# A change to a kernel

A Trainium2 kernel in raw Bass. Each change is traced through the code before it is run; then its result is given, and at the end why.

## The inputs

From the reference program:

~~~python
kernel_name = 'mk_decoder_postln_d1_seqx_r4_c090d8'
~~~

The reference program's inputs, by name, type and shape:

~~~text
x: float32 [4, 512, 512]
ctx_2048: float32 [4, 64, 512]
L0_attn_Wq: float32 [512, 512]
L0_attn_Wk: float32 [512, 512]
L0_attn_Wv: float32 [512, 512]
L0_attn_Wo: float32 [512, 512]
L0_xattn_ln_w: float32 [512]
L0_xattn_ln_b: float32 [512]
L0_xattn_wq: float32 [2048, 512]
L0_xattn_wq_scale: float32 []
L0_xattn_q_in_scale: float32 [512]
L0_xattn_wqx: float32 [2048, 512]
L0_xattn_wqx_scale: float32 []
L0_xattn_qx_in_scale: float32 [512]
L0_xattn_wk: float32 [1024, 512]
L0_xattn_wk_scale: float32 []
L0_xattn_k_in_scale: float32 [512]
L0_xattn_wv: float32 [1024, 512]
L0_xattn_wv_scale: float32 []
L0_xattn_v_in_scale: float32 [512]
L0_xattn_w_kv_x: float32 [2048, 512]
L0_xattn_qln_w: float32 [128]
L0_xattn_qln_b: float32 [128]
L0_xattn_kln_w: float32 [128]
L0_xattn_kln_b: float32 [128]
L0_xattn_qxln_w: float32 [128]
L0_xattn_qxln_b: float32 [128]
L0_xattn_kxln_w: float32 [128]
L0_xattn_kxln_b: float32 [128]
L0_xattn_wproj: float32 [512, 4096]
L0_xattn_proj_w_scale: float32 []
L0_xattn_proj_in_scale: float32 []
L0_xattn_proj_smooth: float32 [4096]
L0_ffn_w_gate_up: float32 [4096, 512]
L0_ffn_w_down: float32 [512, 2048]
~~~

## The kernel

This version passes the check below. Parts that the changes do not touch are left out, as marked.

~~~python
from contextlib import ExitStack
import concourse.bass as bass
from concourse import mybir
F32 = mybir.dt.float32
F16 = mybir.dt.float16
BF16 = mybir.dt.bfloat16
U16 = mybir.dt.uint16
ALU = mybir.AluOpType
ACT = mybir.ActivationFunctionType
AX = mybir.AxisListType
RADD = bass.bass_isa.ReduceOp.add
RMAX = bass.bass_isa.ReduceOp.max
P = 128
NB = 4
S = 512
D = 512
KT = D // P
ST = S // P
NG = 8
SC = 64
F = 2048
FT = F // P
EPS = 1e-5
FP8_MAX = 448.0
FP8_TINY = 2.0 ** -6
FP8_ROUND = 1.5 * 2.0 ** 4
INT_ROUND = 1.5 * 2.0 ** 23
Q, QX, K, V = range(4)
WPART = ((Q,), (QX,), (K, V))
WCOL = {Q: 0, QX: 256, K: 512, V: 640}
WIDE = {Q: 256, QX: 256, K: P, V: P}
WABS = 1024
NABS1, NABS = 2 * F * D // (P * WABS), 3 * F * D // (P * WABS)
SUMS = {4 * (i // 3) + i % 3 + 1: i for i in range(NABS)}
TURN = {4 * n + st: i for i, (n, st) in enumerate((n, st) for n in range(10, 28) for st in ((1, 3) if n < 16 else (1,)))}
KVPART = ((0,), (1, 2), (3,), ())
class Chain:
    def __init__(self, eng, sem):
        self.eng, self.sem, self.base, self.n = eng, sem, 0, 0
    def do(self, ins):
        ins.then_inc(self.sem, 1)
        self.n += 1
    def sync(self):
        self.eng.wait_ge(self.sem, self.base + self.n)
def build(nc, a, out):
    ctx = ExitStack()
    with ctx:
        def sem(name):
            return ctx.enter_context(nc.semaphore(name))
        def sb(stack, name, shape, dt=F32):
            return stack.enter_context(nc.sbuf_tensor(name, shape, dt))
        bank = [ctx.enter_context(nc.psum_tensor(f"bank{i}", [P, 512], F32)) for i in range(8)]
        S0, S1, T0, T1, OB, P0, P1, MB = bank
        SB_, TB_ = [S0, S1], [T0, T1]
        MBh = MB[:, :].bitcast(BF16)
        x1 = sb(ctx, "x1", [P, NB * ST, D])
        identf = sb(ctx, "identf", [P, P])
        identb = sb(ctx, "identb", [P, P], BF16)
        lnc = sb(ctx, "lnc", [P, 2, KT])
        insc = sb(ctx, "insc", [P, 4, KT])
        rinsc = sb(ctx, "rinsc", [P, 4, KT])
        rowsc = sb(ctx, "rowsc", [P, 2, 4, KT])
        srel = sb(ctx, "srel", [P, 4, KT])
        smax = sb(ctx, "smax", [P, 4])
        smaxp = sb(ctx, "smaxp", [P, 4])
        rsmax = sb(ctx, "rsmax", [P, 4])
        hln = sb(ctx, "hln", [P, 8])
        hlq = sb(ctx, "hlq", [P, 4])
        scal = sb(ctx, "scal", [P, 6])
        gain = sb(ctx, "gain", [P, 7])
        gain2 = sb(ctx, "gain2", [P, 7])
        geps = sb(ctx, "geps", [P, 7])
        vgain = sb(ctx, "vgain", [P, 1])
        pscale = sb(ctx, "pscale", [P, 1])
        smT = sb(ctx, "smT", [P, NG, 4])
        rsT = sb(ctx, "rsT", [P, NG, 4])
        cst = sb(ctx, "cst", [P, 6, 8])
        CPOW = cst[:, 4, 0:7]
        asum = sb(ctx, "asum", [P, NABS])
        asum2 = sb(ctx, "asum2", [P, 2])
        asum3 = sb(ctx, "asum3", [P, 2])
        wsc = sb(ctx, "wsc", [P, 2])
        winv = sb(ctx, "winv", [P, 2])
        bnB = sb(ctx, "bnB", [P, 7, 6])
        mvB = sb(ctx, "mvB", [P, 7, 2])
        pad = sb(ctx, "pad", [P, 1])
        gvar = sb(ctx, "gvar", [P, 7])
        rdev = sb(ctx, "rdev", [P, 7])
        mv = sb(ctx, "mv", [P, ST, 2])
        bnA = sb(ctx, "bnA", [P, ST, 6])
        vE = sb(ctx, "vE", [P, ST])
        rstd = sb(ctx, "rstd", [P, ST])
        yb = sb(ctx, "yb", [P, 2, D], BF16)
        terms = sb(ctx, "terms", [P, 4, D], BF16)
        ymag, yck, ysum = terms[:, 0, :], terms[:, 1:3, :], terms[:, 3, :]
        scr_gu = nc.dram_tensor("tern_gu", (P, KT, 2 * F), BF16, kind="Internal").ap()
        scr_dn = nc.dram_tensor("tern_dn", (P, FT, D), BF16, kind="Internal").ap()
        stageAB = ExitStack()
        XQ = sb(stageAB, "XQ", [P, NB, 4, KT, S], BF16)
        stA = ExitStack()
        Wq, Wk, Wv, Wo = (sb(stA, f"W{c}", [P, KT, D]) for c in "qkvo")
        xT = sb(stA, "xT", [P, 2, KT, S])
        qm = sb(stA, "qm", [P, ST, D])
        kA = sb(stA, "kA", [P, ST, D])
        vT = sb(stA, "vT", [P, KT, S])
        pA = sb(stA, "pA", [P, KT, D])
        xn = sb(stA, "xn", [P, ST, D])
        mxA = sb(stA, "mxA", [P, KT])
        suA = sb(stA, "suA", [P, KT])
        riA = sb(stA, "riA", [P, KT])
        stA.close()
        stB = ExitStack()
        wst = sb(stB, "wst", [P, 2, KT, 256])
        wqs = sb(stB, "wqs", [P, 2, 2, KT, 512], F16)
        whk = sb(stB, "whk", [P, KT, 256], F16)
        wlk = sb(stB, "wlk", [P, KT, 256], F16)
        wpst = sb(stB, "wpst", [P, 4, D])
        wp = sb(stB, "wp", [P, 4, D], BF16)
        wkx = sb(stB, "wkx", [P, KT, 256])
        cT = sb(stB, "cT", [P, KT, NB * SC])
        raw = sb(stB, "raw", [P, D])
        nq = sb(stB, "nq", [P, 2, D])
        KV = sb(stB, "KV", [P, 2, ST, 256])
        kn = sb(stB, "kn", [P, ST, P])
        kxr = sb(stB, "kxr", [P, P])
        VB = sb(stB, "VB", [P, 4, 256])
        kxn = sb(stB, "kxn", [P, P])
        qT = sb(stB, "qT", [P, 4, S])
        kT = sb(stB, "kT", [P, S])
        kxT = sb(stB, "kxT", [P, P])
# ... lines 131 to 187 left out
        TT = NB * NG
        wt = wa[:, 0:WABS // 2].bitcast(BF16)
        def split_weights(g, c, k):
            if c in (K, V):
                lo = WCOL[c] - WCOL[K]
                return whk[:, k, lo:lo + P], wlk[:, k, lo:lo + P]
            lo = WCOL[c]
            return wqs[:, g % 2, 0, k, lo:lo + 256], wqs[:, g % 2, 1, k, lo:lo + 256]
        def staged(part, c, k):
            lo = WCOL[c] - WCOL[WPART[part % 3][0]]
            return wst[:, part % 2, k, lo:lo + WIDE[c]]
        def ktile(ap):
            return ap.rearrange("(k p) n -> p k n", p=P)
        @block.sync
        def _(sp):
            def load_xT(b, slot):
                sp.dma_start(xT[:, slot], a["xT"][b].rearrange("(k p) n -> p k n", p=P)).then_inc(xt_loaded[slot], 16)
            load_xT(0, 0)
            sp.dma_start(Wq[:], ktile(a["Wq"])).then_inc(s["w_loadedq"], 16)
            sp.dma_start(Wk[:], ktile(a["Wk"])).then_inc(s["w_loadedk"], 16)
            sp.dma_start(Wv[:], ktile(a["Wv"])).then_inc(s["w_loadedv"], 16)
            for dst, name in ((lnc[:], "lnc"), (insc[:], "insc"), (hln[:], "hln"), (scal[:], "scal"), (smT[:].rearrange("p g c -> p (g c)"), "smooth")):
                sp.dma_start(dst, a[name]).then_inc(s["small_loaded"], 16)
            sp.dma_start(Wo[:], ktile(a["Wo"])).then_inc(s["w_loadedo"], 16)
            for b in range(NB):
                sp.dma_start(x1[:, b * ST:(b + 1) * ST], a["x"][b].rearrange("(t p) n -> p t n", p=P)).then_inc(s["x_loaded"], 16)
            load_xT(1, 1)
            for b in range(2, NB):
                sp.wait_ge(s["vA_made"], ST * (b - 1))
                load_xT(b, b % 2)
            sp.wait_ge(s["yA_made"], ST * NB)
            sp.dma_start(cT[:], ktile(a["ctxT"])).then_inc(s["ctx_loaded"], 16)
            def load_proj(part):
                if part >= 2:
                    sp.wait_ge(s["wl_ready"], 2 * (part - 1))
                lo = WCOL[WPART[part % 3][0]]
                sp.dma_start(wst[:, part % 2], ktile(a["wcat"][part // 3])[:, :, lo:lo + 256]).then_inc(wst_loaded[part % 2], 16)
            def load_context(g):
                if g:
                    sp.wait_ge(s["kvx_made"], 2 * g)
                sp.dma_start(wkx[:], a["wkvx"][g].rearrange("(k p) n -> p k n", p=P)).then_inc(s["wkx_loaded"], 16)
            def load_out(g):
                if g:
                    sp.wait_ge(s["wp_ready"], g)
                sp.dma_start(wpst[:], a["wproj"][g].rearrange("(k p) n -> p k n", p=P)).then_inc(s["wpst_loaded"], 16)
            def copy_vx(u):
                even, odd = (2 * u) % 4, (2 * u + 1) % 4
                sp.wait_ge(s["kvx_out"], u + 1)
                sp.dma_start(VB[SC:P, even, P:2 * P], VB[0:SC, even, 0:P]).then_inc(s["vx_copied"], 16)
                sp.dma_start(VB[0:SC, odd, 0:P], VB[SC:P, odd, P:2 * P]).then_inc(s["vx_copied"], 16)
            abs1 = a["wgu"].rearrange("(n r) (c w) -> n (r c) w", n=NABS1, w=WABS)
            abs2 = a["wdn"].rearrange("(n q r) w -> n q (r w)", n=NABS - NABS1, q=P)
            def load_abs(n):
                if n:
                    sp.wait_ge(s["abs_made"], n)
                sp.dma_start(wa[:], abs1[n] if n < NABS1 else abs2[n - NABS1]).then_inc(s["abs_loaded"], 16)
            gu_cols = ktile(a["wgu"])
            dn_cols = ktile(a["wdn"])
            def piece(gu, dn, i):
                if i < NABS1:
                    return gu[:, i // 4, (i % 4) * WABS:(i % 4 + 1) * WABS]
                return dn[:, 2 * (i - NABS1):2 * (i - NABS1) + 2, :]
            def load_tern(i):
                if i:
                    sp.wait_ge(s["tern_stored"], 16 * i)
                else:
                    sp.wait_ge(s["abs_made"], NABS)
                dst = wa[:] if i < NABS1 else wa[:].rearrange("p (k n) -> p k n", k=2)
                sp.dma_start(dst, piece(gu_cols, dn_cols, i)).then_inc(s["tern_read"], 16)
            def store_tern(i):
                sp.wait_ge(s["tern_made"], i + 1)
                src = wt[:] if i < NABS1 else wt[:].rearrange("p (k n) -> p k n", k=2)
                sp.dma_start(piece(scr_gu, scr_dn, i), src).then_inc(s["tern_stored"], 16)
            def fetch_tern(i):
                if i == 0:
                    sp.wait_ge(s["tern_stored"], 16 * NABS)
                sp.wait_ge(s["proj_q_made"], 4 * (TT - 3 + i))
                sp.wait_ge(s["proj_kv_made"], 3 * (TT - 3 + i))
                if i < 2:
                    sp.dma_start(wgu[:, 2 * i:2 * i + 2, :], scr_gu[:, 2 * i:2 * i + 2, :]).then_inc(tern_loaded[i], 16)
                else:
                    sp.dma_start(wdn[:], scr_dn).then_inc(tern_loaded[i], 16)
            load_proj(0)
            load_proj(1)
            load_context(0)
            load_proj(2)
            load_out(0)
            copy_vx(0)
            sp.wait_ge(s["xq_ready"], KT * NB)
            load_abs(0)
            load_proj(3)
            load_proj(4)
            for n in range(TT):
                g, b = n // NB, n % NB
                if b % 2 and n + 1 < TT:
                    copy_vx((n + 1) // 2)
                if b == 0 and g + 1 < NG:
                    load_out(g + 1)
                if b == 1 and g + 1 < NG:
                    load_context(g + 1)
                if TT - 4 <= n < TT - 1:
                    fetch_tern(n - (TT - 4))
                for T in range(4 * n, 4 * n + 4):
                    if T in SUMS:
                        if SUMS[T] + 1 < NABS:
                            load_abs(SUMS[T] + 1)
                        else:
                            load_tern(0)
                    if T in TURN:
                        store_tern(TURN[T])
                        if TURN[T] + 1 < NABS:
                            load_tern(TURN[T] + 1)
                if b < 3 and 3 * (g + 1) + b + 2 < 3 * NG:
                    load_proj(3 * (g + 1) + b + 2)
            ov = out.rearrange("b (t p) n -> (b t) p n", p=P)
            sp.wait_ge(s["yo_ready"], 1)
            sp.dma_start(ov[0], yo[:, 0]).then_inc(out_stored[0], 16)
            sp.wait_ge(s["yo_ready"], 2)
            sp.dma_start(ov[1], yo[:, 1]).then_inc(out_stored[1], 16)
            for t2 in range(1, NB * ST // 2):
                for par in range(2):
                    sp.wait_ge(s["yo_ready"], t2 * 2 + (par + 1))
                    sp.dma_start(ov[t2 * 2 + par], yo[:, par]).then_inc(out_stored[par], 16)
            for par in range(2):
                sp.wait_ge(out_stored[par], 16 * NB * ST // 2)
        @block.tensor
        def _(pe):
            mm = nc.tensor.matmul
            def product(dst, lhs, rhs, n=KT):
                for k in range(n):
                    ins = mm(dst, lhs(k), rhs(k), start=(k == 0), stop=(k == n - 1))
                return ins
            def turn_xn(b):
                for k in range(KT):
                    if k == 0:
                        pe.wait_ge(s["xn_ready"], ST * b + ST)
                        pe.wait_ge(s["mA_out"], KT * b + KT)
                    for t in range(ST):
                        ins = nc.tensor.transpose(bank[4 + k][:, t * P:(t + 1) * P], xn[:, t, k * P:(k + 1) * P], identf[:])
                    ins.then_inc(s["xA_turned"], 1)
            def stage_a(b, slot, first):
                pe.wait_ge(xt_loaded[slot], 16 * (b // 2) + 16)
                if first:
                    pe.wait_ge(s["w_loadedq"], 16)
                for i in range(ST):
                    if not first:
                        pe.wait_ge(s["yA_added"], ST * b + (i + 1 - ST))
                    product(bank[i][:], lambda k: xT[:, slot, k, i * P:(i + 1) * P], lambda k: Wq[:, k, :]).then_inc(s["qA_made"], 1)
                if not first:
                    turn_xn(b - 1)
                if first:
                    pe.wait_ge(s["w_loadedk"], 16)
                for i in range(ST):
                    pe.wait_ge(s["qA_out"], ST * b + i + 1)
                    product(bank[i][:], lambda k: xT[:, slot, k, i * P:(i + 1) * P], lambda k: Wk[:, k, :]).then_inc(s["kA_made"], 1)
                pe.wait_ge(s["kA_out"], ST * b + ST)
                for e in range(KT):
                    if not first:
                        pe.wait_ge(s["xA_out"], 4 * (KT * b + (e + 1 - KT)))
                    product(bank[4 + e][:], lambda t: qm[:, t, e * P:(e + 1) * P], lambda t: kA[:, t, :]).then_inc(s["sA_made"], 1)
                if first:
                    pe.wait_ge(s["w_loadedv"], 16)
                for f in range(KT):
                    product(bank[f][:], lambda k: Wv[:, k, f * P:(f + 1) * P], lambda k: xT[:, slot, k, :]).then_inc(s["vA_made"], 1)
                if first:
                    pe.wait_ge(s["w_loadedo"], 16)
                pe.wait_ge(s["pA_scaled"], KT * b + KT)
                for f in range(KT):
                    product(bank[4 + f][:], lambda e: pA[:, e, f * P:(f + 1) * P], lambda e: Wo[:, e, :]).then_inc(s["mA_made"], 1)
                pe.wait_ge(s["vA_out"], KT * b + KT)
                pe.wait_ge(s["mA_out"], KT * b + KT)
                for i in range(ST):
                    product(bank[i][:], lambda f: vT[:, f, i * P:(i + 1) * P], lambda f: qm[:, f, :]).then_inc(s["yA_made"], 1)
            pe.wait_ge(s["ident_set"], 2)
            for b in range(NB):
                stage_a(b, b % 2, b == 0)
            turn_xn(NB - 1)
            def project(dst, c, n, j):
                b = n % NB
                for k in range(KT):
                    for m, w in enumerate(split_weights(n // NB, c, k)):
                        ins = mm(dst, XQ[:, b, c, k, j * P:(j + 1) * P], w,
                                 start=(k == 0 and m == 0), stop=(k == KT - 1 and m == 1))
                return ins
            def proj_q(n, j):
                for i, c in enumerate((Q, QX)):
                    if n % NB == 0 and j == 0:
                        pe.wait_ge(s["wl_ready"], 6 * (n // NB) + 2 * (i + 1))
                    ins = project(P0[:, 256 * i:256 * i + 256], c, n, j)
                ins.then_inc(s["proj_q_made"], 1)
            def proj_kv(n, part):
                if 3 * n + part:
                    pe.wait_ge(s["kv_out"], 3 * n + part)
                if n % NB == 0 and part == 0:
                    pe.wait_ge(s["wl_ready"], 6 * (n // NB) + 6)
                if part == 0:
                    pe.wait_ge(s["kvx_out"], n // 2 + 1)
                    if n >= 2:
                        pe.wait_ge(s["kxt_out"], (n - 1) // 2 + 1)
                for i, j in enumerate(KVPART[part]):
                    for c, lo in ((K, 0), (V, P)):
                        ins = project(P1[:, 256 * i + lo:256 * i + lo + P], c, n, j)
                ins.then_inc(s["proj_kv_made"], 1)
            def kvx(u):
                for k in range(KT):
                    ins = mm(P1[:, 0:256], cT[:, k, (u % 2) * P:(u % 2 + 1) * P], wkx[:, k, :], start=(k == 0), stop=(k == KT - 1))
                ins.then_inc(s["kvx_made"], 1)
            def turn_q(n, j):
                pe.wait_ge(s["nq_ready"], 4 * n + j + 1)
                for h in range(4):
                    ins = nc.tensor.transpose(MB[:, h * P:(h + 1) * P], nq[:, j % 2, h * P:(h + 1) * P], identf[:])
                ins.then_inc(s["qt_made"], 1)
            def turn_k(n):
                pe.wait_ge(s["nq_ready"], 4 * n + 3)
                for t in range(ST):
                    ins = nc.tensor.transpose(MB[:, t * P:(t + 1) * P], kn[:, t, :], identf[:])
                ins.then_inc(s["kt_made"], 1)
            def turn_kx(n):
                pe.wait_ge(s["ident_set"], 2)
                pe.wait_ge(s["nq_ready"], 4 * n + 1)
                pe.wait_ge(s["kv_out"], 3 * n + 3)
                nc.tensor.transpose(P1[:, 256:256 + P], kxn[:, :], identf[:]).then_inc(s["kxt_made"], 1)
# ... lines 410 to 423 left out
            def turn_x(t, par):
                pe.wait_ge(s["xi_made"], t + 1)
                if par or not (isinstance(t, int) and t == 0):
                    pe.wait_ge(s["xit_out"], t)
                for k in range(KT):
                    ins = nc.tensor.transpose(MBh[:, k * P:(k + 1) * P], xib[:, k * P:(k + 1) * P], identb[:])
                ins.then_inc(s["xit_made"], 1)
            def project_out(T):
                pe.wait_ge(s["cq_ready"], T + 1)
                for c in range(4):
                    ins = mm(P0[:, :], cq[:, T % 2, c * P:(c + 1) * P], wp[:, c, :], start=(c == 0), stop=(c == 3))
                ins.then_inc(s["out_made"], 1)
# ... lines 436 to 454 left out
            def pair(g, b, first, last):
                n = 4 * g + b
                nxt = not (last and b == 3)
                for st in range(ST):
                    T = 4 * n + st
# ... lines 460 to 475 left out
                    def next_proj():
                        if T >= 3:
                            pe.wait_ge(s["acc_done"], T - 2)
                        if st < 3:
                            proj_kv(n + 1, st)
                        pe.wait_ge(s["raw_out"], 4 * n + 4 + st)
                        proj_q(n + 1, st)
# ... lines 483 to 495 left out
                    for h in range(2):
# ... lines 497 to 507 left out
                        if h == 0 and st in (1, 2) and nxt:
                            if st == 1:
                                pe.wait_ge(s["xs_sub"], n + 1)
                            else:
                                pe.wait_ge(s["qt_out"], 4 * n + 4 + 1)
                            turn_q(n + 1, st - 1)
                    if st == 2 and nxt and b % 2:
                        turn_kx(n + 1)
                    if st and T >= 2:
                        if b == 0 and st == 2:
                            pe.wait_ge(s["wp_ready"], g + 1)
                        if T >= 3:
                            pe.wait_ge(s["acc_done"], T - 2)
                        pe.wait_ge(s["raw_out"], 4 * n + 4 + (st + 1 if nxt else 0))
                        project_out(T - 2)
                    if st == 3 and nxt:
                        pe.wait_ge(s["kt_out"], n + 2)
                        turn_q(n + 1, 2)
                    if st == 0:
                        if nxt:
                            if b % 2:
# ... lines 529 to 531 left out
                                kvx((n + 1) // 2)
                            else:
                                proj_kv(n + 1, 0)
                        pe.wait_ge(s["qt_out"], 4 * n + 4)
# ... lines 536 to 548 left out
            for b in range(NB):
                pair(0, b, True, False)
            for g in range(1, NG - 1):
                for b in range(NB):
                    pair(g, b, False, False)
            for b in range(NB):
                pair(NG - 1, b, False, True)
            LT = 4 * TT
            def gate_up(t, par, j, first):
                if j == 0:
                    pe.wait_ge(s["xit_out"], t + 1)
                for half in range(2):
                    dst = bank[(2 * j + half) % 4]
                    if j >= 2 or not first:
                        if half == 0:
                            pe.wait_ge(s["silu_done"], 4 * t + (j - 1))
                        else:
                            pe.wait_ge(s["h_made"], 4 * t + (j - 1))
                    col = half * F + j * D
# ... lines 568 to 570 left out
            def turn_h(t, u):
                pe.wait_ge(s["hb_ready"], 4 * t + 2 * u + 2)
                if t:
                    pe.wait_ge(s["ht_out"], 2 * t + (u - 1))
                half = bank[4 + u][:, :].bitcast(BF16)
                for c in range(8):
                    ins = nc.tensor.transpose(half[:, c * P:(c + 1) * P], hb[:, (8 * u + c) * P:(8 * u + c + 1) * P], identb[:])
                ins.then_inc(s["ht_made"], 1)
            def down(t):
                if t:
                    pe.wait_ge(s["y_ready"], t)
                for c in range(FT):
                    if c % 8 == 0:
                        pe.wait_ge(s["ht_out"], 2 * t + c // 8 + 1)
                    ins = mm(bank[6][:], hT[:, c, :], wdn[:, c, :], start=(c == 0), stop=(c == FT - 1))
                ins.then_inc(s["dn_made"], 1)
            NT = NB * ST
# ... lines 588 to 612 left out
        def _(act):
            act_f = nc.scalar.activation
            def copy(dst, src):
                return act_f(dst, src, ACT.Copy)
            def x_out(b):
                for k in range(KT):
                    act.wait_ge(s["xA_turned"], KT * b + k + 1)
                    for c in range(4):
                        act_f(XQ[:, b, c, k, :], bank[4 + k][:], ACT.Identity, bias=rowsc[:, 1, c, k:k + 1],
                              scale=rowsc[:, 0, c, k:k + 1]).then_inc(s["xA_out"], 1)
# ... lines 623 to 643 left out
            def split_high(part, ks):
                act.wait_ge(wst_loaded[part % 2], 16 * (part // 2) + 16)
                for c in WPART[part % 3]:
                    for k in ks:
                        ins = act_f(split_weights(part // 3, c, k)[0], staged(part, c, k), ACT.Copy, scale=srel[:, c, k:k + 1])
                ins.then_inc(s["wh_ready"], 1)
            def rows_proj(g):
                act.wait_ge(s["wpst_loaded"], 16 * g + 16)
                for c in range(4):
                    ins = copy(wp[:, c, :], wpst[:, c, :])
                ins.then_inc(s["wp_ready"], 1)
            def raw_kv(n, j, par):
                act.wait_ge(s["proj_q_made"], 4 * n + j + 1)
                if not (isinstance(n, int) and 4 * n + j == 0):
                    act.wait_ge(s["nq_ready"], 4 * n + j)
                copy(raw[:, :], P0[:, :]).then_inc(s["raw_out"], 1)
                kv_copy(n, j, par)
            def kv_copy(n, part, par):
                if KVPART[part]:
                    act.wait_ge(s["proj_kv_made"], 3 * n + part + 1)
                    lo, hi = KVPART[part][0], KVPART[part][-1] + 1
                    copy(KV[:, par, lo:hi, :].rearrange("p t c -> p (t c)"), P1[:, 0:256 * (hi - lo)]).then_inc(s["kv_out"], 1)
            def kvx_out(u):
                act.wait_ge(s["kvx_made"], u + 1)
                copy(kxr[:, :], P1[:, 0:P])
                for half in range(2):
                    lo = half * SC
                    ins = copy(VB[lo:lo + SC, (2 * u + half) % 4, half * P:(half + 1) * P], P1[lo:lo + SC, P:2 * P])
                ins.then_inc(s["kvx_out"], 1)
            def qt_out(n, j):
                act.wait_ge(s["qt_made"], 4 * n + j + 1)
                for c in range(2):
                    ins = act_f(qT[:, 2 * c:2 * c + 2, j * P:(j + 1) * P], MB[:, c * 256:(c + 1) * 256].rearrange("p (h s) -> p h s", h=2),
                                ACT.Identity, scale=hlq[:, 2 * c:2 * c + 1], bias=hlq[:, 2 * c + 1:2 * c + 2])
                ins.then_inc(s["qt_out"], 1)
            def kt_out(n):
                act.wait_ge(s["kt_made"], n + 1)
                act_f(kT[:, :], MB[:, :], ACT.Identity, scale=hln[:, 2:3], bias=hln[:, 3:4]).then_inc(s["kt_out"], 1)
            def kxt_out(u):
                act.wait_ge(s["kxt_made"], u + 1)
                act_f(kxT[:, :], P1[:, 256:256 + P], ACT.Identity, scale=hln[:, 6:7], bias=hln[:, 7:8]).then_inc(s["kxt_out"], 1)
# ... lines 685 to 700 left out
            def sum_abs(n):
                act.wait_ge(s["abs_loaded"], 16 * n + 16)
                act_f(wa[:], wa[:], ACT.Abs, accum_out=asum[:, n:n + 1]).then_inc(s["abs_made"], 1)
            def tern_scale(i):
                w = 0 if i < NABS1 else 1
                if i == 0:
                    act.wait_ge(s["winv_ready"], 1)
                act.wait_ge(s["tern_read"], 16 * i + 16)
                act_f(wa[:], wa[:], ACT.Copy, scale=winv[:, w:w + 1], bias=INT_ROUND).then_inc(s["tern_scaled"], 1)
            def tern_round(i):
                act.wait_ge(s["tern_scaled"], i + 1)
                act_f(wt[:], wa[:], ACT.Copy, bias=-INT_ROUND).then_inc(s["tern_int"], 1)
            def xt_out(t, par):
                act.wait_ge(s["xit_made"], t + 1)
                copy(xiT[:, t % 3, :, :], MBh[:, 0:512].rearrange("p (c s) -> p c s", c=4)).then_inc(s["xit_out"], 1)
            def xi_out(t, par):
                act.wait_ge(s["xi_added"], t + 1)
                if t:
                    act.wait_ge(s["xit_made"], t)
                act_f(xib[:], xi[:], ACT.Copy, bias=-INT_ROUND).then_inc(s["xi_made"], 1)
            def x_norm(t):
                act.wait_ge(s["rstdX_ready"], t + 1)
                act_f(x1[:, t, :], x1[:, t, :], ACT.Identity, scale=rsC[:, 0:1], bias=nbC[:, 0:1]).then_inc(s["xn_done"], 1)
            def ob_out(T):
                act.wait_ge(s["av_made"], T + 1)
                if T >= 2:
                    act.wait_ge(s["cq_ready"], T - 1)
                for c in range(4):
                    ins = act_f(yb[:, T % 2, c * P:(c + 1) * P], OB[:, c * P:(c + 1) * P], ACT.Copy, scale=rsT[:, T // 16, c:c + 1])
                ins.then_inc(s["ob_out"], 1)
            def pair(g, b, first, last):
                n = 4 * g + b
                nxt = not (last and b == 3)
                for st in range(ST):
                    T = 4 * n + st
# ... lines 736 to 762 left out
                    if st == 2:
                        if nxt and b % 2:
                            kxt_out((n + 1) // 2)
                    if T in SUMS:
                        sum_abs(SUMS[T])
                    if T in TURN:
                        tern_scale(TURN[T])
                        tern_round(TURN[T])
                    if b == 0 and st == 1 and not first:
                        act.wait_ge(s["out_made"], T - 1)
# ... lines 773 to 780 left out
                    if b < 3 and not last and st in (2, 3):
                        split_high(3 * (g + 1) + b, (0, 1) if st == 2 else (2, 3))
                    if st == 0:
                        if nxt and b % 2:
# ... lines 785 to 789 left out
            for b in range(NB):
                pair(0, b, True, False)
            for g in range(1, NG - 1):
                for b in range(NB):
                    pair(g, b, False, False)
            for b in range(NB):
                pair(NG - 1, b, False, True)
            LT = 4 * TT
            ob_out(LT - 1)
            NT = NB * ST
            def silu(t, par, j, first=False):
                act.wait_ge(s["gu_made"], 8 * t + 2 * j + 1)
                if not (first and j < 2):
                    act.wait_ge(s["h_made"], 4 * t + (j - 1))
                act_f(hs[:, j % 2, :], bank[(2 * j) % 4][:], ACT.Silu, scale=am2[:, t % 4, 0:1]).then_inc(s["silu_done"], 1)
            def hb_out(t, j, first):
                act.wait_ge(s["hr_added"], 4 * t + j + 1)
                if j == 0 and not first:
                    act.wait_ge(s["ht_made"], 2 * t)
                act_f(hb[:, j * D:(j + 1) * D], hi_[:, j * D:(j + 1) * D], ACT.Copy, bias=-INT_ROUND).then_inc(s["hb_ready"], 1)
            def h_out(t, u):
                act.wait_ge(s["ht_made"], 2 * t + u + 1)
                if u == 0 and t:
                    act.wait_ge(s["dn_made"], t)
                copy(hT[:, 8 * u:8 * u + 8, :], bank[4 + u][:, :].bitcast(BF16).rearrange("p (c s) -> p c s", c=8)).then_inc(s["ht_out"], 1)
            def y_norm(t, par):
                act.wait_ge(s["rstdY_ready"], t + 1)
                if t >= 2:
                    act.wait_ge(out_stored[par], 16 * (t // 2))
                act_f(yo[:, par], y[:, par], ACT.Identity, scale=rsC[:, 1:2], bias=nbC[:, 1:2]).then_inc(s["yo_ready"], 1)
# ... lines 820 to 842 left out
        def _(dve):
# ... lines 844 to 888 left out
            def ln_rows(src, dst, done, each, rows):
# ... lines 890 to 897 left out
                for t in range(ST):
                    ins = v.tensor_scalar(dst(t), src(t), mv[:, t, 0:1], rstd[:, t:t + 1], ALU.subtract, ALU.mult)
                    if each:
                        ins.then_inc(done, 1)
                    else:
                        own.do(ins)
            dve.wait_ge(s["x_loaded"], 16 * NB)
# ... lines 905 to 928 left out
            def split_low(part, half):
                dve.wait_ge(s["wh_ready"], 2 * part + half + 1)
                for c in WPART[part % 3]:
                    for k in (2 * half, 2 * half + 1):
                        wh, wl = split_weights(part // 3, c, k)
                        ins = v.scalar_tensor_tensor(out=wl, in0=staged(part, c, k), scalar=srel[:, c, k:k + 1],
                                                     in1=wh, op0=ALU.mult, op1=ALU.subtract)
                ins.then_inc(s["wl_ready"], 1)
            def head_stats(n, j, par):
                dve.wait_ge(s["raw_out"], 4 * n + j + 1)
                for h in range(4):
                    v.bn_stats(bnB[:, h, :], raw[:, h * P:(h + 1) * P])
                slots = list(range(4))
                for i, t in enumerate(KVPART[j]):
                    if i == 0:
                        dve.wait_ge(s["kv_out"], 3 * n + j + 1)
                    v.bn_stats(bnB[:, 4 + i, :], KV[:, par, t, 0:P])
                    slots.append(4 + i)
                if j == 0 and n % 2 == 0:
                    dve.wait_ge(s["kvx_out"], n // 2 + 1)
                    v.bn_stats(bnB[:, 6, :], kxr[:, :])
                    slots.append(6)
                own.do(v.memset(pad[:], 0.0))
                own.sync()
                for h in slots:
                    ins = v.bn_aggr(mvB[:, h, :], bnB[:, h, :])
                ins.then_inc(s["bn_ready"], 1)
            def head_norm(n, j, par):
                dve.wait_ge(s["stats_ready"], 4 * n + j + 1)
                if j == 0 and n % 2 == 0:
                    v.tensor_scalar(kxn[:, :], kxr[:, :], mvB[:, 6, 0:1], rdev[:, 6:7], ALU.subtract, ALU.mult)
                for i, t in enumerate(KVPART[j]):
                    v.tensor_scalar(kn[:, t, :], KV[:, par, t, 0:P], mvB[:, 4 + i, 0:1], rdev[:, 4 + i:5 + i], ALU.subtract, ALU.mult)
                for h in range(4):
                    ins = v.tensor_scalar(nq[:, j % 2, h * P:(h + 1) * P], raw[:, h * P:(h + 1) * P], mvB[:, h, 0:1], rdev[:, h:h + 1],
                                          ALU.subtract, ALU.mult)
                ins.then_inc(s["nq_ready"], 1)
            def scale_rows(T, st):
                for h in range(2):
                    dve.wait_ge(s["exp_done"], 2 * T + h + 1)
                    own.do(v.reciprocal(ri[:, h:h + 1], su[:, st, h:h + 1]))
                    own.sync()
                    v.tensor_scalar(pr[:, h, :], pr[:, h, :], ri[:, h:h + 1], None, ALU.mult).then_inc(s["pr_scaled"], 1)
            def round_terms(T):
                par = T % 2
                dve.wait_ge(s["ob_out"], T + 1)
                own.do(v.tensor_scalar(yb[:, par], yb[:, par], FP8_MAX, -FP8_MAX, ALU.min, ALU.max))
                own.sync()
                own.do(v.tensor_scalar(ymag.bitcast(U16), yb[:, par].bitcast(U16), 0x7F80, None, ALU.bitwise_and))
                own.sync()
                own.do(v.tensor_scalar(yck[:, par], ymag, FP8_TINY, FP8_ROUND, ALU.max, ALU.mult))
                own.sync()
                own.do(v.tensor_tensor(ysum, yb[:, par], yck[:, par], ALU.add))
                own.sync()
                if T >= 2:
                    dve.wait_ge(s["out_made"], T - 1)
                v.tensor_tensor(cq[:, par, :], ysum, yck[:, par], ALU.subtract).then_inc(s["cq_ready"], 1)
            def accumulate(T, slot):
                dve.wait_ge(s["out_made"], T + 1)
                v.scalar_tensor_tensor(out=x1[:, slot, :], in0=P0[:, :], scalar=pscale[:, 0:1], in1=x1[:, slot, :],
                                       op0=ALU.mult, op1=ALU.add).then_inc(s["acc_done"], 1)
            dve.wait_ge(s["yA_made"], ST * NB)
            dve.wait_ge(s["wh_ready"], 1)
            own.do(v.memset(mvB[:], 0.0))
            own.sync()
            for part in range(3):
                split_low(part, 0)
                split_low(part, 1)
            for j in range(4):
                quant_x(NB - 1, j)
                head_stats(0, j, 0)
                if j < 3:
                    head_norm(0, j, 0)
            NT = NB * ST
            def stats(src, slot, done):
                own.do(v.bn_stats(bnC[:, slot, :], src))
                own.sync()
                v.memset(padC[:], 0.0)
                v.bn_aggr(mvC[:, slot, :], bnC[:, slot, :]).then_inc(done, 1)
            def scales(t, w):
                own.do(v.tensor_scalar(am[:, w, 1:2], am[:, w, 0:1], EPS, 1.0 / 127.0, ALU.max, ALU.mult))
                own.sync()
                own.do(v.reciprocal(am2[:, t % 4, 2 + w:3 + w], am[:, w, 1:2]))
                own.do(v.tensor_scalar(am2[:, t % 4, w:w + 1], am[:, w, 1:2], wsc[:, w:w + 1], None, ALU.mult))
                own.sync()
            def x_stats(t):
                stats(x1[:, t, :], 0, s["varX_ready"])
            def x_prepare(t, par):
                dve.wait_ge(s["xn_done"], t + 1)
                own.do(v.tensor_reduce(am[:, 0, 0:1], x1[:, t, :], AX.X, ALU.max, apply_absolute_value=True))
                own.sync()
                scales(t, 0)
                if par or not (isinstance(t, int) and t == 0):
                    dve.wait_ge(s["xi_made"], t)
                v.tensor_scalar(xi[:], x1[:, t, :], am2[:, t % 4, 2:3], INT_ROUND, ALU.mult, ALU.add).then_inc(s["xi_added"], 1)
            def tern_clip(i):
                dve.wait_ge(s["tern_int"], i + 1)
                v.tensor_scalar(wt[:], wt[:], 1.0, -1.0, ALU.min, ALU.max).then_inc(s["tern_made"], 1)
            def sums_ready():
                dve.wait_ge(s["abs_made"], NABS)
                v.tensor_reduce(asum2[:, 0:1], asum[:, 0:NABS1], AX.X, ALU.add)
                v.tensor_reduce(asum2[:, 1:2], asum[:, NABS1:NABS], AX.X, ALU.add).then_inc(s["abs_ready"], 1)
            def means_ready():
                dve.wait_ge(s["absum_ready"], 1)
                own.do(v.tensor_scalar(wsc[:, 0:1], asum3[:, 0:1], 1.0 / (2 * F * D), EPS, ALU.mult, ALU.max))
                own.do(v.tensor_scalar(wsc[:, 1:2], asum3[:, 1:2], 1.0 / (F * D), EPS, ALU.mult, ALU.max))
                own.sync()
                v.reciprocal(winv[:], wsc[:]).then_inc(s["winv_ready"], 1)
            def pair(g, b, first, last):
                n = 4 * g + b
                nxt = not (last and b == 3)
                for st in range(ST):
                    T = 4 * n + st
                    if T >= 3 and st != 1:
                        accumulate(T - 3, (4 * b + st - 3) % 16)
                    for h in range(2):
                        dve.wait_ge(s["scores_made"], 2 * T + h + 1)
                        v.tensor_reduce(nmx[:, st, h:h + 1], SB_[h][:], AX.X, ALU.max, negate=True).then_inc(s["max_ready"], 1)
                    if st == 0:
                        head_norm(n, 3, b % 2)
                    elif nxt:
                        head_norm(n + 1, st - 1, (b + 1) % 2)
                    scale_rows(T, st)
                    if nxt and st in (1, 3):
                        head_stats(n + 1, st, (b + 1) % 2)
                    if T:
                        round_terms(T - 1)
                    if nxt and st == 2:
                        head_stats(n + 1, st, (b + 1) % 2)
                    if n == 8 and st == 1:
                        sums_ready()
                    if n == 9 and st == 1:
                        means_ready()
                    if T - 1 in TURN:
                        tern_clip(TURN[T - 1])
                    if n == TT - 1 and st:
                        x_prepare(st - 1, (st - 1) % 2)
                    if n == TT - 1:
                        x_stats(st)
                    if b < 3 and not last and st == 3:
                        split_low(3 * (g + 1) + b, 0)
                    if st == 0:
                        if T >= 2:
                            accumulate(T - 2, (4 * b - 2) % 16)
                        if b and not last:
                            split_low(3 * (g + 1) + b - 1, 1)
                        dve.wait_ge(s["xs_made"], n + 1)
                        xs = MB[:, :].rearrange("p (t h s) -> p t h s", h=2, t=ST)
                        own.do(v.tensor_reduce(xmx[:, :, :], xs, AX.X, ALU.max))
                        own.sync()
                        v.tensor_tensor(px[:].rearrange("p t h s -> p (t h) s"), MB[:, :].rearrange("p (u s) -> p u s", s=SC),
                                        xmx[:].rearrange("p t h -> p (t h)").unsqueeze(2).to_broadcast([P, 2 * ST, SC]),
                                        ALU.subtract).then_inc(s["xs_sub"], 1)
                        dve.wait_ge(s["xexp_done"], n + 1)
                        own.do(v.tensor_reduce(su[:, :, 2:4], px[:, :, :, :], AX.X, ALU.add))
                        own.sync()
                        own.do(v.reciprocal(rix[:], su[:, :, 2:4]))
                        own.sync()
                        v.tensor_tensor(px[:].rearrange("p t h s -> p (t h) s"), px[:].rearrange("p t h s -> p (t h) s"),
                                        rix[:].rearrange("p t h -> p (t h)").unsqueeze(2).to_broadcast([P, 2 * ST, SC]),
                                        ALU.mult).then_inc(s["px_scaled"], 1)
                        if nxt:
                            head_stats(n + 1, 0, (b + 1) % 2)
            for b in range(NB):
                pair(0, b, True, False)
            for g in range(1, NG - 1):
                for b in range(NB):
                    pair(g, b, False, False)
            for b in range(NB):
                pair(NG - 1, b, False, True)
            LT = 4 * TT
            accumulate(LT - 3, 13)
            round_terms(LT - 1)
            accumulate(LT - 2, 14)
            def h_make(t, par, j):
                dve.wait_ge(s["gu_made"], 8 * t + 2 * j + 2)
                dve.wait_ge(s["silu_done"], 4 * t + j + 1)
                v.scalar_tensor_tensor(out=hh[:, par, j * D:(j + 1) * D], in0=bank[(2 * j + 1) % 4][:], scalar=am2[:, t % 4, 0:1],
                                       in1=hs[:, j % 2, :], op0=ALU.mult, op1=ALU.mult).then_inc(s["h_made"], 1)
            def h_scales(t, par):
                dve.wait_ge(s["h_made"], 4 * t + 4)
                own.do(v.tensor_reduce(am[:, 1, 0:1], hh[:, par, :], AX.X, ALU.max, apply_absolute_value=True))
                own.sync()
                scales(t, 1)
            def h_round(t, par, j, first):
                if not first:
                    dve.wait_ge(s["hb_ready"], 4 * t + (j - 3))
                v.tensor_scalar(hi_[:, j * D:(j + 1) * D], hh[:, par, j * D:(j + 1) * D], am2[:, t % 4, 3:4], INT_ROUND,
                                ALU.mult, ALU.add).then_inc(s["hr_added"], 1)
            def y_make(t, par):
                dve.wait_ge(s["dn_made"], t + 1)
                if t >= 2:
                    dve.wait_ge(s["yo_ready"], t - 1)
                v.scalar_tensor_tensor(out=y[:, par], in0=bank[6][:], scalar=am2[:, t % 4, 1:2], in1=x1[:, t, :],
                                       op0=ALU.mult, op1=ALU.add).then_inc(s["y_ready"], 1)
                dve.wait_ge(s["y_ready"], t + 1)
                if t:
                    dve.wait_ge(s["rstdY_ready"], t)
                stats(y[:, par], 1, s["varY_ready"])
            h_make(0, 0, 0)
            h_make(0, 0, 1)
            accumulate(LT - 1, 15)
            h_make(0, 0, 2)
            h_make(0, 0, 3)
            for t in range(NT):
                h_scales(t, t % 2)
                for j in range(4):
                    if t + 1 < NT:
                        h_make(t + 1, (t + 1) % 2, j)
                    if j == 0:
                        for i in range(4):
                            h_round(t, t % 2, i, t == 0)
                    if j == 1 and t:
                        y_make(t - 1, (t - 1) % 2)
                    if j == 2 and t + 3 < NT:
                        x_prepare(t + 3, (t + 1) % 2)
                if t + 4 < NT:
                    x_stats(t + 4)
            y_make(NT - 1, 1)
        @block.gpsimd
        def _(pool):
            g = nc.gpsimd
            own = Chain(pool, s["pool_own"])
            for m in (identf, identb):
                own.do(g.memset(m[:], 0.0))
            own.sync()
            for m in (identf, identb):
                g.affine_select(out=m[:], in_=m[:], compare_op=ALU.not_equal, fill=1.0, base=0, pattern=[[-1, P]],
                                channel_multiplier=1).then_inc(s["ident_set"], 1)
            for i, c in enumerate((32.0, 1.0 / P, EPS, 0.5, -0.5, -1.0)):
                own.do(g.memset(cst[:, i, :], c))
            own.sync()
            pool.wait_ge(s["insc_max"], 1)
            g.partition_all_reduce(smax[:], smaxp[:], P, RMAX).then_inc(s["smax_ready"], 1)
            for i in range(2 * NB):
                pool.wait_ge(s["varA_ready"], i + 1)
                own.do(g.tensor_tensor(vE[:], mv[:, :, 1], cst[:, 2, 0:ST], ALU.add))
                own.sync()
                g.tensor_tensor(rstd[:], vE[:], cst[:, 4, 0:ST], ALU.pow).then_inc(s["rstdA_ready"], 1)
            def deviations(tile):
                pool.wait_ge(s["bn_ready"], tile + 1)
                own.do(g.tensor_tensor(gvar[:], mvB[:, :, 1], geps[:], ALU.add))
                own.sync()
                g.tensor_tensor(rdev[:], gvar[:], CPOW, ALU.pow).then_inc(s["stats_ready"], 1)
            def pair(gr, b, first, last):
                n = 4 * gr + b
                nxt = not (last and b == 3)
                for st in range(ST):
                    T = 4 * n + st
                    if nxt:
                        deviations(4 * n + 4 + st)
                    if n == 8 and st == 1:
                        pool.wait_ge(s["abs_ready"], 1)
                        g.partition_all_reduce(asum3[:], asum2[:], P, RADD).then_inc(s["absum_ready"], 1)
            pool.wait_ge(s["yA_made"], ST * NB)
            g.memset(VB[:], 0.0).then_inc(s["vx_cleared"], 1)
            for j in range(4):
                deviations(j)
            for b in range(NB):
                pair(0, b, True, False)
            for gr in range(1, NG - 1):
                for b in range(NB):
                    pair(gr, b, False, False)
            for b in range(NB):
                pair(NG - 1, b, False, True)
            def deviation(slot, var, count, used, done):
                pool.wait_ge(var, count)
                own.do(g.tensor_tensor(vC[:, slot:slot + 1], mvC[:, slot, 1:2], cst[:, 2, 0:1], ALU.add))
                own.do(g.tensor_tensor(nmC[:, slot:slot + 1], mvC[:, slot, 0:1], cst[:, 5, 0:1], ALU.mult))
                own.sync()
                if count > 1:
                    pool.wait_ge(used, count - 1)
                own.do(g.tensor_tensor(rsC[:, slot:slot + 1], vC[:, slot:slot + 1], cst[:, 4, 0:1], ALU.pow))
                own.sync()
                g.tensor_tensor(nbC[:, slot:slot + 1], nmC[:, slot:slot + 1], rsC[:, slot:slot + 1], ALU.mult).then_inc(done, 1)
            def of_x(t):
                deviation(0, s["varX_ready"], t + 1, s["xn_done"], s["rstdX_ready"])
            def of_y(t):
                deviation(1, s["varY_ready"], t + 1, s["yo_ready"], s["rstdY_ready"])
            NT = NB * ST
            for t in range(4):
                of_x(t)
            for t in range(NT):
                if t:
                    of_y(t - 1)
                if t + 4 < NT:
                    of_x(t + 4)
            of_y(NT - 1)
def layout(i):
    import numpy as np
    def cols(x):
        return np.ascontiguousarray(np.asarray(x).reshape(KT, P).T)
    wq, wqx, wk, wv = (np.asarray(i[f"L0_xattn_{n}"]) for n in ("wq", "wqx", "wk", "wv"))
    wkv = np.asarray(i["L0_xattn_w_kv_x"])
    wproj = np.asarray(i["L0_xattn_wproj"]).T
    smooth = np.asarray(i["L0_xattn_proj_smooth"])
    half = NG * 256
    def of(x, g, n):
        return x[g * n:(g + 1) * n]
    return {
        "x": np.asarray(i["x"]),
        "xT": np.asarray(i["x"]).transpose(0, 2, 1),
        "ctxT": np.asarray(i["ctx_2048"]).reshape(NB * SC, D).T,
        "Wq": i["L0_attn_Wq"], "Wk": i["L0_attn_Wk"], "Wv": i["L0_attn_Wv"], "Wo": i["L0_attn_Wo"],
        "lnc": np.stack([cols(i["L0_xattn_ln_w"]), cols(i["L0_xattn_ln_b"])], axis=1),
        "insc": np.stack([cols(i[f"L0_xattn_{n}_in_scale"]) for n in ("q", "qx", "k", "v")], axis=1),
        "hln": np.stack([np.asarray(i[f"L0_xattn_{n}"]) for n in
                         ("qln_w", "qln_b", "kln_w", "kln_b", "qxln_w", "qxln_b", "kxln_w", "kxln_b")], axis=1),
        "scal": np.broadcast_to(np.stack([np.asarray(i[f"L0_xattn_{n}"]).reshape(()) for n in
                                          ("wq_scale", "wqx_scale", "wk_scale", "wv_scale", "proj_w_scale", "proj_in_scale")]), (P, 6)),
        "smooth": np.stack([np.concatenate([of(smooth, g, 256), of(smooth[half:], g, 256)]) for g in range(NG)]).reshape(NG * 4, P).T,
        "wcat": np.stack([np.concatenate([of(wq, g, 256), of(wqx, g, 256), of(wk, g, P), of(wv, g, P)]).T for g in range(NG)]),
        "wkvx": np.stack([np.concatenate([of(wkv, g, P), of(wkv[NG * P:], g, P)]).T for g in range(NG)]),
        "wproj": np.stack([np.concatenate([of(wproj, g, 256), of(wproj[half:], g, 256)]) for g in range(NG)]),
        "wgu": np.asarray(i["L0_ffn_w_gate_up"]).T,
        "wdn": np.asarray(i["L0_ffn_w_down"]).T,
    }
def kernel(**inputs):
    import numpy as np
    import concourse.bacc as bacc
    from concourse.bass_utils import run_bass_kernel_spmd
    nc = bacc.Bacc("TRN2", target_bir_lowering=False, num_devices=1)
    arrays = {f"in_{k}": np.ascontiguousarray(v) for k, v in layout(inputs).items()}
    aps = {k[3:]: nc.dram_tensor(k, v.shape, mybir.dt.from_np(v.dtype), kind="ExternalInput").ap() for k, v in arrays.items()}
    out = nc.dram_tensor("out_rows", (NB, S, D), F32, kind="ExternalOutput").ap()
    build(nc, aps, out)
    r = run_bass_kernel_spmd(nc, [arrays], core_ids=[0])
    return r.results[0]["out_rows"]
~~~

## The check

Each version is built for the chip and then run in the instruction-level simulator with its race detector on. The run must end, and the outputs must be finite and agree with the reference within bounds. A version can fail by a data race, a semaphore race, a deadlock, NaN or inf, wrong values, a read of memory that it has not written, or a refusal by the build. The simulator fills memory that was never written with NaN and refuses most reads of bytes that still belong to an earlier tile.

## Change 1, to the kernel above

~~~diff
--- before.py
+++ after.py
@@ -31,8 +31,9 @@
 WIDE = {Q: 256, QX: 256, K: P, V: P}
 WABS = 1024
 NABS1, NABS = 2 * F * D // (P * WABS), 3 * F * D // (P * WABS)
-SUMS = {4 * (i // 3) + i % 3 + 1: i for i in range(NABS)}
-TURN = {4 * n + st: i for i, (n, st) in enumerate((n, st) for n in range(10, 28) for st in ((1, 3) if n < 16 else (1,)))}
+SUMS = {i: i for i in range(NABS)}
+TURN = {16 * g + 4 * b + st: i for i, (g, b, st) in enumerate(
+    [(g, b, st) for g in range(2, NG - 1) for b, st in ((1, 1), (2, 1), (3, 1), (3, 2), (3, 3))][:NABS])}
 KVPART = ((0,), (1, 2), (3,), ())
 class Chain:
     def __init__(self, eng, sem):
@@ -1055,9 +1056,9 @@
                         round_terms(T - 1)
                     if nxt and st == 2:
                         head_stats(n + 1, st, (b + 1) % 2)
-                    if n == 8 and st == 1:
+                    if n == 6 and st == 1:
                         sums_ready()
-                    if n == 9 and st == 1:
+                    if n == 7 and st == 1:
                         means_ready()
                     if T - 1 in TURN:
                         tern_clip(TURN[T - 1])
@@ -1177,7 +1178,7 @@
                     T = 4 * n + st
                     if nxt:
                         deviations(4 * n + 4 + st)
-                    if n == 8 and st == 1:
+                    if n == 6 and st == 1:
                         pool.wait_ge(s["abs_ready"], 1)
                         g.partition_all_reduce(asum3[:], asum2[:], P, RADD).then_inc(s["absum_ready"], 1)
             pool.wait_ge(s["yA_made"], ST * NB)
~~~

### Trace

1. The diff, in order.
 - `SUMS`: decides at which T ACT runs `sum_abs` and SP runs `load_abs`. It touches `wa`, `asum`, `abs_loaded` and `abs_made`.
 - `TURN`: decides at which T `tern_scale`/`tern_round` (ACT), `tern_clip` (DVE) and `store_tern`/`load_tern` (SP) run. It touches `wa`, `wt`, the scratch tensors and the `tern_*` semaphores.
 - DVE: `sums_ready` moves from n=8 to n=6 and `means_ready` from n=9 to n=7. They touch `asum2`, `wsc` and `winv`.
 - Pool: `partition_all_reduce` into `asum3` moves from n=8 to n=6.

2. Constants. NABS1 = 2·2048·512/131072 = 16 and NABS = 24. Old SUMS: i=0,1,2 at T=1,2,3; i=12 at T=17; i=23 at T=31. T=4n is always free. New SUMS: i at T=i, for T=0..23, so st=0 is used too. New TURN has 5 groups of 5, cut to 24: i=0 at T=37 (n=9, st=1), and i=23 at 16·6+12+2 = 110.

3. Are the sums complete before they are used? `sums_ready` runs at T=25 and waits `abs_made` ≥ 24; the last `sum_abs` stands at T=23. Pool waits `abs_ready` at n=6, `means_ready` waits `absum_ready` at n=7, and `tern_scale(0)` at T=37 waits `winv_ready`. That chain is ordered by its waits.

4. Is the single `wa` buffer safe? `load_abs(n)` waits `abs_made` ≥ n, and `sum_abs(n)` waits `abs_loaded` ≥ 16n+16. One DMA at a time is in flight on that semaphore, so a full count means landed data. `load_tern(0)` waits `abs_made` ≥ 24. No overlap arises.

5. First trips of SP against ACT. `load_abs(0)` is issued before the loop. At n=0, SP passes `load_out(1)` (waits `wp_ready` ≥ 1), then T=0 issues `load_abs(1)` after `abs_made` 1, and so on; at T=3 it issues `load_abs(4)`. At n=1, does `copy_vx(1)` block a load that ACT needs first? It waits `kvx_out` ≥ 2, which ACT gives in its st=0 tail after `sum_abs(4)`. Load 4 was already issued in n=0, so that passes. `load_context(1)` waits `kvx_made` ≥ 2, given by PE at n=1, st=0. That passes too.

6. The b=0 trip, n=4 (g=1, T=16..19). SP's program order there is `if b == 0 and g + 1 < NG: load_out(g + 1)` first, then the T loop. `load_out(2)` begins `sp.wait_ge(s["wp_ready"], g)` with g=2, so two `rows_proj` calls must have finished. Load 16 was issued at T=15 in n=3. Load 17 is issued only at SP's T=16, behind `load_out(2)`.

7. Where does ACT give the second `wp_ready`? In ACT's `pair`, the order is `if T in SUMS: sum_abs(SUMS[T])`, then TURN, then `if b == 0 and st == 1 and not first: act.wait_ge(s["out_made"], T - 1)`. The body after that wait is left out. The printed wait is the guard for overwriting `wp`: at T=17 it asks for `out_made` 16, which is `project_out(15)`, the last reader of group 0's `wp`. PE agrees: it waits `wp_ready` ≥ g+1 at b=0, st=2. So the group 1 copy into `wp` comes behind that guard, hence behind `sum_abs(17)`.

8. Closing the cycle: ACT at T=17 runs `sum_abs(17)`, waiting `abs_loaded` ≥ 288. That needs `load_abs(17)`, which SP has not issued, since SP stands in `load_out(2)` waiting `wp_ready` ≥ 2. That increment is later in ACT's own stream. Does any other engine increment `wp_ready` or issue load 17? `rows_proj` is its only printed incrementer and SP the only loader. ACT and SP wait on each other for ever.

9. Did the old map avoid this? At T=17 it had i=12, loaded at SP's T=15 in n=3, since T=16 was not in SUMS. ACT therefore reached `rows_proj` with its load already issued. The extra st=0 entry consumes that prefetched load.

10. TURN, briefly. Its entries skip b=0, so no turn stands before `load_out`'s increment at st=1. The run of st=1,2,3 at b=3 makes ACT at T+1 depend on DVE's `tern_clip` at T+1; that depends on ACT lines left out. It lies at T≥61, beyond the stall.

11. Ranking: the SP/ACT cycle at T=17 is fixed by program order and independent of timing. No earlier race or stale read was found. The one inference is the unprinted `rows_proj` call, pinned by the `out_made` guard and PE's wait. The expected outcome is a hang in the fifth pair.

Verdict before the run: it deadlocks (chance of passing: 5 in 100).

### Result

The version deadlocked.

~~~text
DeadlockException: Deadlock detected!
simulate(): machine quiescent with 27 timeline(s) still parked — deadlock:
  core 0 I-13461: parked on SemWait { wait: SyncWait { sync_type: semaphore, id: 175, ant_name: Some("abs_loaded"), wait_mode: sem_ge_imm, wait_value: Some(288), wait_reg: None }, receive_overhead_ns: 8 }
  core 0 I-137: parked on SemWait { wait: SyncWait { sync_type: semaphore, id: 172, ant_name: Some("wp_ready"), wait_mode: sem_ge_imm, wait_value: Some(2), wait_reg: None }, receive_overhead_ns: 0 }
  core 0 I-18718: parked on SemWait { wait: SyncWait { sync_type: semaphore, id: 151, ant_name: Some("exp_done"), wait_mode: sem_ge_imm, wait_value: Some(37), wait_reg: None }, receive_overhead_ns: 7 }
[cut]
~~~

## Trying a fix

Steps 6 to 8 found it: `abs_loaded` 288 is 16·17+16, ACT's wait in `sum_abs(17)`; `wp_ready` 2 is SP's in `load_out(2)`. The `exp_done` 37 wait is DVE's, in `scale_rows(18)`, downstream. Load 17 must be issued before SP waits for `wp_ready`.

~~~diff
--- before.py
+++ after.py
@@ -283,6 +283,4 @@
                 if b % 2 and n + 1 < TT:
                     copy_vx((n + 1) // 2)
-                if b == 0 and g + 1 < NG:
-                    load_out(g + 1)
                 if b == 1 and g + 1 < NG:
                     load_context(g + 1)
@@ -299,4 +297,6 @@
                         if TURN[T] + 1 < NABS:
                             load_tern(TURN[T] + 1)
+                if b == 0 and g + 1 < NG:
+                    load_out(g + 1)
                 if b < 3 and 3 * (g + 1) + b + 2 < 3 * NG:
                     load_proj(3 * (g + 1) + b + 2)
~~~

SP now issues loads 17 to 20 during n=4, and only then waits for `wp_ready` 2; the `wpst` contents are first needed a group later. All counts stay. The remaining risk is TURN at T=45, 46, 47: `tern_scale(3)` at T=46 needs `tern_clip(2)`, which stands behind `round_terms(45)` in DVE's T=46. If the left-out `ob_out(45)` call follows the TURN block in ACT, a second deadlock shows. Chance of passing: 66 in 100.

The patched version passed the check.

The run confirms that the new order ends the deadlock and that the `TURN` run at T=45 to 47 does not stall there; the forecast's doubt rested on left-out lines. No chip ran the patched version. It cures the fault and keeps the whole change; the early issue of `load_out` is given up. "Load 17 must be issued before SP waits" is too strong: `rows_proj` could instead precede `sum_abs(17)` on ACT.

## Why change 1 failed

An in-order stream cannot pass a wait that is met only by a later instruction of the engine it keeps waiting; this follows from the program order of the two queues. With the old map, i=12 stood at T=17 and its load was issued at T=15, since T=16 held none. By the code, such a cycle would hang a chip too; no chip was run.

The trace in hindsight. The verdict was right. Steps 6 to 8 decided it, and they hold. One number is false: in step 10 the first run of turns at b=3 is that of g=2, at T=45 to 47, so it begins at T=45 and not at T=61; that is still beyond the stall, and the verdict does not rest on it. Step 7 inferred the place of the left-out `rows_proj` call from the printed `out_made` guard and PE's wait, and the message fits that place. Step 10's doubt about consecutive turns at b=3 rested on left-out lines; the patched version keeps that `TURN`, so in the simulator it does not stall.

To carry over. When work that waits on a DMA is moved to another slot of one engine's loop, check on the issuing queue which waits stand before that DMA, and whether any is met only by an instruction that stands after the moved work on that engine.
